# Edge-gated graph neural network layers with degree normalisation and layer norm

A Trainium2 kernel in raw Bass, and a series of changes to it. Each change is traced through the code, then its result is given.

The kernel first sorts edges by source block: the vector engine counts them, the tensor engine turns one-hot tiles into ranks in `bank_s`, and the gpsimd queue scatters payloads into `slot_table`. Each layer then runs three loops: `NODE_STEPS` projects the nodes and stores `qx_table`, `A_STEPS` gathers edge ends and computes the gates and their row sums, and `B_STEPS` adds the weighted neighbour rows into `acc`. Most work buffers come in pairs indexed by `h` or `j`, and several names are views of `p3`, `acc` or `k_weighted`. Ordering is by explicit semaphores, including between instructions of one engine, where the `Steps` class counts a chain with `mark` and `wait`. After the last layer `total` is normalised along its features and stored.

## The inputs

The reference program's inputs, by name, type and shape:

~~~text
x: float32 [12500, 64]
src: int32 [200000]
dst: int32 [200000]
L0_gnn_nb_W: float32 [3, 64, 64]
L0_gnn_nb_b: float32 [3, 64]
L0_gnn_self_W: float32 [3, 64, 64]
L0_gnn_self_b: float32 [3, 64]
L0_gnn_att1_W: float32 [3, 128, 64]
L0_gnn_att1_b: float32 [3, 64]
L0_gnn_att2_W: float32 [3, 64, 1]
L0_gnn_att2_b: float32 [3, 1]
~~~

## The kernel

This version passes the check below.

~~~python
from contextlib import ExitStack
import concourse.bass as bass
from concourse import mybir
F32 = mybir.dt.float32
BF16 = mybir.dt.bfloat16
I32 = mybir.dt.int32
ALU = mybir.AluOpType
ACT = mybir.ActivationFunctionType
AX = mybir.AxisListType
ds = bass.ds
GAMMA, ZETA = -0.45, 1.05
PARTS = 128
def ceil_div(a, b):
    return -(-a // b)
class Steps:
    def __init__(self, sem, base=0):
        self.sem, self.base, self.n = sem, base, 0
    def mark(self, instruction):
        self.n += 1
        return instruction.then_inc(self.sem, 1)
    def wait(self, engine):
        engine.wait_ge(self.sem, self.base + self.n)
def build(nc, x, src, dst, nb_W, nb_b, self_W, self_b, att1_W, att1_b, att2_W, att2_b, out):
    NODES, HID = x.shape
    EDGES = src.shape[0]
    LAYERS = nb_W.shape[0]
    U = 8
    GRP = 4
    BLOCKS = ceil_div(NODES, PARTS)
    NODE_STEPS = ceil_div(BLOCKS, 2 * GRP)
    NB = NODE_STEPS * 2 * GRP
    FULL = NODES // PARTS
    LAST = NODES - FULL * PARTS
    EC = EDGES // PARTS
    EREST = EDGES - EC * PARTS
    SORT_STEPS = ceil_div(EC + (EREST > 0), 2 * U)
    ECP = SORT_STEPS * 2 * U
    EMPTY = ECP * PARTS - EDGES
    TILES = ceil_div(EDGES + BLOCKS * (PARTS - 1), 4 * U * PARTS) * 4 * U
    A_STEPS = TILES // (2 * U)
    B_STEPS = TILES // (4 * U)
    AHEAD = 4 * U
    SLOTS = max(TILES, ceil_div(EDGES + BLOCKS * (PARTS - 1) + EMPTY, PARTS))
    NONE = BLOCKS + 1
    TABLE = NB * PARTS
    ctx = ExitStack()
    with ctx:
        def sb(name, shape, dt):
            return ctx.enter_context(nc.sbuf_tensor(name, shape, dt))
        def sem(name):
            return ctx.enter_context(nc.semaphore(name))
        def two(name):
            return [sem(f"{name}{h}") for h in range(2)]
        slot_table = nc.dram_tensor("slot_table", (PARTS * SLOTS, 2), I32, kind="Internal").ap()
        qx_table = nc.dram_tensor("qx_table", (TABLE, 2 * HID), F32, kind="Internal").ap()
        y_table = nc.dram_tensor("y_table", (TABLE, HID), F32, kind="Internal").ap()
        kept_x = nc.dram_tensor("kept_x", (A_STEPS * PARTS, U * HID), F32, kind="Internal").ap()
        iota_i = sb("iota_i", [PARTS, PARTS], I32)
        iota_b = sb("iota_b", [PARTS, PARTS], BF16)
        iota_f = sb("iota_f", [PARTS, PARTS], F32)
        part_i = sb("part_i", [PARTS, 1], I32)
        part_f = sb("part_f", [PARTS, 1], F32)
        upto = sb("upto", [PARTS, PARTS], BF16)
        after = sb("after", [PARTS, PARTS], BF16)
        before_f = sb("before_f", [PARTS, PARTS], F32)
        ident_b = sb("ident_b", [PARTS, PARTS], BF16)
        ident_f = sb("ident_f", [PARTS, PARTS], F32)
        zeros_b = sb("zeros_b", [PARTS, 512], BF16)
        ones_f = sb("ones_f", [PARTS, 1], F32)
        real_b = sb("real_b", [PARTS, 1], BF16)
        real_t = sb("real_t", [PARTS, 1], F32)
        eps = sb("eps", [PARTS, 1], F32)
        x_cur = sb("x_cur", [PARTS, NB, HID], F32)
        total = sb("total", [PARTS, NB, HID], F32)
        acc = sb("acc", [PARTS, NB, HID], F32)
        p3 = sb("p3", [PARTS, NB * 3 * HID], BF16)
        p3v = p3[:, :].rearrange("p (b s d) -> p b s d", s=3, d=HID)
        d_node = sb("d_node", [PARTS, NB], F32)
        d3 = sb("d3", [PARTS, 3, NB], BF16)
        rows_sum = sb("rows_sum", [PARTS, NB], F32)
        stat = sb("stat", [PARTS, 4, NB], F32)
        row_lo = sb("row_lo", [PARTS, TILES + AHEAD], BF16)
        col_lo = sb("col_lo", [PARTS, TILES + AHEAD], BF16)
        col_hi = sb("col_hi", [PARTS, TILES + AHEAD], BF16)
        col_id = sb("col_id", [PARTS, TILES + AHEAD], I32)
        mask = sb("mask", [PARTS, TILES + AHEAD], F32)
        block_of = sb("block_of", [1, TILES], I32)
        raw = p3[:, 0:4 * ECP].bitcast(I32).rearrange("p (w c) -> p w c", w=2)
        row_in = raw[:, 0, :]
        col_in = raw[:, 1, :]
        payload = p3[:, 4 * ECP:8 * ECP].bitcast(I32).rearrange("p (c w) -> p c w", w=2)
        bucket = p3[:, 8 * ECP:9 * ECP]
        acc_flat = acc[:, :, :].rearrange("p b d -> p (b d)")
        slots_in = acc_flat[:, 0:2 * SLOTS].bitcast(I32).rearrange("p (c w) -> p c w", w=2)
        started = acc_flat[:, 2 * SLOTS:2 * SLOTS + 256].bitcast(BF16)
        counts = acc_flat[:, 2 * SLOTS + 256:2 * SLOTS + 256 + PARTS]
        lane_hits = acc_flat[:, 2 * SLOTS + 384:2 * SLOTS + 384 + ECP // 2].bitcast(BF16)
        col_tmp = x_cur[:, :, :].rearrange("p b d -> p (b d)")[:, 0:TILES].bitcast(I32)
        w_all = sb("w_all", [HID, LAYERS, 2 * HID], F32)
        bias_all = sb("bias_all", [2 * HID, LAYERS], F32)
        a1_all = sb("a1_all", [PARTS, LAYERS, 2 * HID], F32)
        b1_all = sb("b1_all", [PARTS, LAYERS, HID], F32)
        a2_all = sb("a2_all", [PARTS, LAYERS, HID], F32)
        b2_all = sb("b2_all", [PARTS, LAYERS], F32)
        w_cur = sb("w_cur", [HID, 2 * HID], F32)
        bias_cur = sb("bias_cur", [2 * HID, 1], F32)
        a1_cur = sb("a1_cur", [PARTS, 2 * HID], F32)
        b1_cur = sb("b1_cur", [PARTS, HID], F32)
        a2_cur = sb("a2_cur", [PARTS, HID], F32)
        b2_cur = sb("b2_cur", [PARTS, 1], F32)
        def ring(name, shape, dt):
            return [sb(f"{name}{h}", shape, dt) for h in range(2)]
        onehot = ring("onehot", [PARTS, U, PARTS], BF16)
        onehot_t = ring("onehot_t", [PARTS, U, PARTS], BF16)
        index = ring("index", [PARTS, U], I32)
        pay = ring("pay", [PARTS, U, 2], I32)
        got = ring("got", [PARTS, U, 2 * HID], F32)
        hidden = ring("hidden", [PARTS, U, HID], F32)
        small = ring("small", [PARTS, 5, U], F32)
        small_i = ring("small_i", [PARTS, 3, U], I32)
        mask3 = ring("mask3", [PARTS, U, 3], BF16)
        rank_f = ring("rank_f", [PARTS, U], F32)
        junk = sb("junk", [PARTS, PARTS], F32)
        g_edge = ring("g_edge", [PARTS, 2, U], F32)
        g_weighted = sb("g_weighted", [PARTS, U, PARTS], F32)
        k_edge = ring("k_edge", [PARTS, 3, U], F32)
        k_weighted = sb("k_weighted", [PARTS, U, PARTS], F32)
        k_x = ring("k_x", [PARTS, U, HID], F32)
        k_d = sb("k_d", [PARTS, 2, U], F32)
        x_t = ring("x_t", [HID, GRP * PARTS], F32)
        f_t = [k_weighted[:, h * GRP:(h + 1) * GRP, :].rearrange("p g m -> p (g m)") for h in range(2)]
        qx = ring("qx", [PARTS, GRP, 2 * HID], F32)
        rest = [hidden[h][:, :, :].rearrange("p (w g) d -> p w g d", w=2) for h in range(2)]
        cnt = sb("cnt", [PARTS, 4], F32)
        cnt_i = sb("cnt_i", [PARTS, 2], I32)
        cnt_w = sb("cnt_w", [PARTS, PARTS], F32)
        bank = [ctx.enter_context(nc.psum_tensor(f"bank{i}", [PARTS, 512], F32)) for i in range(8)]
        bank_t = [bank[h][:, :].bitcast(BF16).rearrange("p (k m) -> p k m", k=U) for h in range(2)]
        bank_p = [bank[2 + h][:, :].rearrange("p (k d) -> p k d", k=U) for h in range(2)]
        bank_r = bank[6]
        bank_s = bank[4]
        bank_d = [[bank[4 + 2 * j + q][:, :].rearrange("p (k m) -> p k m", k=U // 2) for q in range(2)]
                  for j in range(2)]
        s_rows, s_load = sem("s_rows"), sem("s_load")
        pool_go, pe_go, dve_go, sp_go = sem("pool_go"), sem("pe_go"), sem("dve_go"), sem("sp_go")
        s_iota, s_const, s_open, s_fillsrc, s_fill = (
            sem("s_iota"), sem("s_const"), sem("s_open"), sem("s_fillsrc"), sem("s_fill"))
        s_edges_in = sem("s_edges_in")
        s_chain, s_count = sem("s_chain"), sem("s_count")
        s_hist, s_tiles, s_starts, s_blk, s_blkuse = (
            sem("s_hist"), sem("s_tiles"), sem("s_starts"), sem("s_blk"), sem("s_blkuse"))
        s_pay, s_onehot, s_rank, s_pick, s_rest, s_idx, s_scat = (
            two("s_pay"), two("s_onehot"), two("s_rank"), two("s_pick"), two("s_rest"), two("s_idx"), two("s_scat"))
        s_slot = sem("s_slot")
        s_back, s_edges = sem("s_back"), sem("s_edges")
        n_cur = sem("n_cur")
        n_x, n_xt, n_xtc, n_f, n_fc, n_pq, n_q, n_qst = (
            two("n_x"), two("n_xt"), two("n_xtc"), two("n_f"), two("n_fc"), two("n_pq"), two("n_q"), two("n_qst"))
        n_ch = sem("n_ch")
        a_idx, a_got, a_kept, a_onehot, a_tr, a_trc, a_p, a_add, a_sum, a_sig, a_m3, a_row = (
            two("a_idx"), two("a_got"), sem("a_kept"), two("a_onehot"), two("a_tr"), two("a_trc"), two("a_p"),
            two("a_add"), two("a_sum"), two("a_sig"), two("a_m3"), two("a_row"))
        a_ch = sem("a_ch")
        m_rows, m_ch, m_sqrt, m_d, m_y, m_yst = (
            sem("m_rows"), sem("m_ch"), sem("m_sqrt"), sem("m_d"), sem("m_y"), sem("m_yst"))
        g_idx, g_edges, g_got, g_w, g_o, g_acc = (
            two("g_idx"), two("g_edges"), two("g_got"), sem("g_w"), two("g_o"), sem("g_acc"))
        k_edges, k_xin, k_onehot, k_tr, k_trc, k_w, k_o, k_acc = (
            two("k_edges"), two("k_xin"), two("k_onehot"), two("k_tr"), two("k_trc"), sem("k_w"), two("k_o"),
            sem("k_acc"))
        k_rows = [two("k_rows_a"), two("k_rows_b")]
        k_sel = [two("k_sel_a"), two("k_sel_b")]
        b_ch, b_add = sem("b_ch"), sem("b_add")
        l_end = sem("l_end")
        f_ch, f_sqrt, f_out, f_done = sem("f_ch"), sem("f_sqrt"), sem("f_out"), sem("f_done")
        ROW_LOADS = 16 * (1 + (EREST > 0))
        loads = [0]
        GOT = 16 * U
        block = ctx.enter_context(nc.Block())
        @block.sync
        def _(sp):
            def load(to, of):
                loads[0] += 16
                sp.dma_start(to, of).then_inc(s_load, 16)
            sp.wait_ge(s_open, 1)
            for to, of, signal in ((row_in, src, s_rows), (col_in, dst, s_load)):
                sp.dma_start(to[:, 0:EC], of[0:EC * PARTS].rearrange("(p c) -> p c", c=EC)).then_inc(signal, 16)
                if EREST:
                    sp.dma_start(to[0:EREST, EC:EC + 1],
                                 of[EC * PARTS:EDGES].rearrange("(p c) -> p c", c=1)).then_inc(signal, 16)
            loads[0] += ROW_LOADS
            sp.wait_ge(s_fillsrc, 1)
            sp.dma_start(slot_table.rearrange("(p c) w -> p c w", c=SLOTS), slots_in).then_inc(s_fill, 16)
            load(total[:, 0:FULL, :], x[0:FULL * PARTS, :].rearrange("(b p) d -> p b d", p=PARTS))
            if LAST:
                load(total[0:LAST, FULL, :], x[FULL * PARTS:NODES, :])
            load(w_all[:, :, 0:HID], nb_W.rearrange("l k m -> k l m"))
            load(w_all[:, :, HID:2 * HID], self_W.rearrange("l k m -> k l m"))
            load(a1_all[0:HID, :, 0:HID], att1_W[:, 0:HID, :].rearrange("l k m -> k l m"))
            load(a1_all[HID:2 * HID, :, HID:2 * HID], att1_W[:, HID:2 * HID, :].rearrange("l k m -> k l m"))
            with nc.allow_non_contiguous_dma(reason="a few hundred biases"):
                for l in range(LAYERS):
                    load(bias_all[0:HID, l:l + 1], nb_b[l].rearrange("(p c) -> p c", c=1))
                    load(bias_all[HID:2 * HID, l:l + 1], self_b[l].rearrange("(p c) -> p c", c=1))
            load(b1_all[:, :, :], att1_b.partition_broadcast(PARTS))
            load(a2_all[:, :, :], att2_W.rearrange("l k o -> l (k o)").partition_broadcast(PARTS))
            load(b2_all[:, :], att2_b.rearrange("l o -> (l o)").partition_broadcast(PARTS))
            for h in range(2):
                sp.wait_ge(s_scat[h], GOT * SORT_STEPS)
            sp.dma_start(slots_in, slot_table.rearrange("(p c) w -> p c w", c=SLOTS)).then_inc(s_back, 16)
            with sp.Fori(0, LAYERS) as l:
                with sp.Fori(0, NODE_STEPS) as b:
                    for h in range(2):
                        sp.wait_ge(n_q[h], l * NODE_STEPS + b + 1)
                        sp.dma_start(qx_table[ds((b * 2 + h) * (GRP * PARTS), GRP * PARTS), :]
                                     .rearrange("(g p) d -> p g d", p=PARTS), qx[h][:, :, :]).then_inc(n_qst[h], 16)
                with sp.Fori(0, A_STEPS) as b:
                    sp.wait_ge(a_got[1], (l * A_STEPS + b + 1) * GOT)
                    sp.dma_start(kept_x[ds(b * PARTS, PARTS), :].rearrange("p (k d) -> p k d", k=U),
                                 got[1][:, :, HID:2 * HID]).then_inc(a_kept, 16)
                sp.wait_ge(m_y, l + 1)
                sp.dma_start(y_table.rearrange("(b p) d -> p b d", p=PARTS), x_cur[:, :, :]).then_inc(m_yst, 16)
                sp.wait_ge(a_kept, (l + 1) * (16 * A_STEPS))
                sp.sem_inc(sp_go, 1)
                with sp.Fori(0, B_STEPS) as b:
                    for j in range(2):
                        sp.wait_ge(k_o[j], l * B_STEPS + b)
                        sp.dma_start(k_x[j][:, :, :], kept_x[ds((b * 2 + j) * PARTS, PARTS), :]
                                     .rearrange("p (k d) -> p k d", k=U)).then_inc(k_xin[j], 16)
            sp.wait_ge(f_out, 1)
            sp.dma_start(out[0:FULL * PARTS, :].rearrange("(b p) d -> p b d", p=PARTS),
                         total[:, 0:FULL, :]).then_inc(f_done, 16)
            if LAST:
                sp.dma_start(out[FULL * PARTS:NODES, :], total[0:LAST, FULL, :]).then_inc(f_done, 16)
            sp.wait_ge(f_done, 16 * (1 + (LAST > 0)))
        @block.gpsimd
        def _(pool):
            pool.iota(iota_i[:, :], [[1, PARTS]], base=0, channel_multiplier=0).then_inc(s_iota, 1)
            pool.iota(part_i[:, :], [[0, 1]], base=0, channel_multiplier=1).then_inc(s_iota, 1)
            pool.wait_ge(s_fill, 16)
            with pool.Fori(0, SORT_STEPS) as g:
                for h in range(2):
                    pool.wait_ge(s_pay[h], g + 1)
                    pool.wait_ge(s_idx[h], g + 1)
                    pool.sem_inc(pool_go, 1)
                    for k in range(U):
                        pool.indirect_dma_start(
                            slot_table, bass.IndirectOffsetOnAxis(ap=index[h][:, k:k + 1], axis=0),
                            pay[h][:, k, :], None).then_inc(s_scat[h], 16)
            with pool.Fori(0, LAYERS) as l:
                pool.wait_ge(n_cur, l + 1)
                pool.sem_inc(pool_go, 1)
                with pool.Fori(0, NODE_STEPS) as b:
                    n = l * NODE_STEPS + b
                    for h in range(2):
                        pool.wait_ge(n_qst[h], n * 16)
                        pool.sem_inc(pool_go, 1)
                        pool.tensor_copy(qx[h][:, :, HID:2 * HID],
                                         x_cur[:, ds((b * 2 + h) * GRP, GRP), :]).then_inc(n_x[h], 1)
                for h in range(2):
                    pool.wait_ge(n_qst[h], (l + 1) * (16 * NODE_STEPS))
                pool.sem_inc(pool_go, 1)
                with pool.Fori(0, A_STEPS) as b:
                    g = l * A_STEPS + b
                    for h in range(2):
                        pool.wait_ge(a_idx[h], l * (A_STEPS + 1) + b + 1)
                        pool.wait_ge(a_add[h], g)
                        if h == 1:
                            pool.wait_ge(a_kept, g * 16)
                        pool.sem_inc(pool_go, 1)
                        for k in range(U):
                            pool.indirect_dma_start(
                                got[h][:, k, :], None, qx_table,
                                bass.IndirectOffsetOnAxis(ap=index[h][:, k:k + 1], axis=0)
                            ).then_inc(a_got[h], 16)
                pool.wait_ge(a_kept, (l + 1) * (16 * A_STEPS))
                pool.wait_ge(m_yst, (l + 1) * 16)
                pool.sem_inc(pool_go, 1)
                with pool.Fori(0, B_STEPS) as b:
                    for j in range(2):
                        pool.wait_ge(g_idx[j], l * (B_STEPS + 1) + b + 1)
                        pool.wait_ge(g_o[j], l * B_STEPS + b)
                        pool.sem_inc(pool_go, 1)
                        for k in range(U):
                            pool.indirect_dma_start(
                                got[j][:, k, 0:HID], None, y_table,
                                bass.IndirectOffsetOnAxis(ap=index[j][:, k:k + 1], axis=0)
                            ).then_inc(g_got[j], 16)
        @block.tensor
        def _(pe):
            mm = nc.tensor.matmul
            turn = nc.tensor.transpose
            def plus(to, lhsT, rhs):
                return mm(to, lhsT, rhs, start=False, stop=True, skip_group_check=True)
            pe.wait_ge(s_const, 1)
            pe.wait_ge(s_count, BLOCKS)
            mm(bank[5][:, 0:1], counts, ones_f[:, :], start=True, stop=True).then_inc(s_hist, 1)
            pe.wait_ge(s_tiles, 1)
            mm(bank[7][:, 0:1], before_f[:, :], cnt[:, 1:2], start=True, stop=True).then_inc(s_starts, 1)
            mm(bank_s[:, 0:PARTS], cnt_w[:, :], before_f[:, :], start=True, stop=True, skip_group_check=True)
            with pe.Fori(0, SORT_STEPS) as g:
                for h in range(2):
                    pe.wait_ge(s_onehot[h], g + 1)
                    for k in range(U):
                        plus(bank_s[:, 0:PARTS], upto[:, :], onehot[h][:, k, :]).then_inc(s_rank[h], 1)
                        pe.wait_ge(s_pick[h], g * U + (k + 1))
                        plus(bank_s[:, 0:PARTS], after[:, :], onehot[h][:, k, :]).then_inc(s_rest[h], 1)
            for c, at in enumerate(range(0, TILES, 512)):
                w = min(512, TILES - at)
                pe.wait_ge(s_blk, c + 1)
                mm(bank[5][0:1, 0:w], real_b[:, :], started[:, 0:w], start=True, stop=True).then_inc(s_blkuse, 1)
            pe.wait_ge(s_edges, 1)
            blk = [pe.alloc_register(f"pe_blk{k}") for k in range(U)]
            with pe.Fori(0, LAYERS) as l:
                pe.wait_ge(n_cur, l + 1)
                pe.sem_inc(pe_go, 1)
                with pe.Fori(0, NODE_STEPS) as b:
                    n = l * NODE_STEPS + b
                    for h in range(2):
                        pe.wait_ge(n_x[h], n + 1)
                        pe.sem_inc(pe_go, 1)
                        for i in range(GRP):
                            last = turn(bank[h][0:HID, i * PARTS:(i + 1) * PARTS], qx[h][:, i, HID:2 * HID],
                                        ident_f[:, :])
                        last.then_inc(n_xt[h], 1)
                    for h in range(2):
                        pe.wait_ge(n_xtc[h], n + 1)
                        mm(bank[2 + h][:, :], w_cur[:, :], x_t[h][:, :], start=True, stop=True).then_inc(n_f[h], 1)
                    for h in range(2):
                        pe.wait_ge(n_fc[h], n + 1)
                        pe.wait_ge(n_q[h], n)
                        for i in range(GRP):
                            last = mm(bank[4 + h][:, i * PARTS:(i + 1) * PARTS], f_t[h][:, i * PARTS:(i + 1) * PARTS],
                                      a1_cur[:, :], start=True, stop=True)
                        last.then_inc(n_pq[h], 1)
                mm(bank_r[:, :], zeros_b[:, 0:PARTS], zeros_b[:, :], start=True, stop=True, skip_group_check=True)
                with pe.Fori(0, A_STEPS) as b:
                    g = l * A_STEPS + b
                    for h in range(2):
                        pe.load(blk, block_of[0:1, ds((b * 2 + h) * U, U)])
                        at = [pe.snap(r, min_val=0, max_val=BLOCKS - 1) for r in blk]
                        pe.wait_ge(a_onehot[h], g + 1)
                        for k in range(U):
                            last = turn(bank_t[h][:, k, :], onehot[h][:, k, :], ident_b[:, :])
                        last.then_inc(a_tr[h], 1)
                        pe.wait_ge(a_trc[h], g + 1)
                        pe.wait_ge(a_add[h], g)
                        for k in range(U):
                            for s in range(3):
                                last = mm(bank_p[h][:, k, :], onehot_t[h][:, k, :],
                                          p3v[:, ds(at[k], 1), s, :].rearrange("p o d -> p (o d)"),
                                          start=(s == 0), stop=(s == 2))
                        last.then_inc(a_p[h], 1)
                        pe.wait_ge(a_m3[h], g + 1)
                        for k in range(U):
                            last = plus(bank_r[:, ds(at[k] * 4, 3)], onehot[h][:, k, :], mask3[h][:, k, :])
                        last.then_inc(a_row[h], 1)
                plus(bank_r[:, 0:4], zeros_b[:, 0:PARTS], zeros_b[:, 0:4]).then_inc(m_rows, 1)
                def turn_columns(j, n):
                    pe.wait_ge(k_onehot[j], n)
                    for k in range(U):
                        last = turn(bank_t[j][:, k, :], onehot[j][:, k, :], ident_b[:, :])
                    last.then_inc(k_tr[j], 1)
                turn_columns(0, l * (B_STEPS + 1) + 1)
                with pe.Fori(0, B_STEPS) as b:
                    g = l * B_STEPS + b
                    for j in range(2):
                        used = [l * (B_STEPS + 1) + b, g]
                        pe.wait_ge(k_trc[j], used[j] + 1)
                        for q in range(2):
                            pe.wait_ge(k_sel[j][q], g)
                            for k in range(U // 2):
                                for s in range(3):
                                    last = mm(bank_d[j][q][:, k, 0:NB], onehot_t[j][:, q * (U // 2) + k, :],
                                              d3[:, s, :], start=(s == 0), stop=(s == 2))
                            last.then_inc(k_rows[j][q], 1)
                        turn_columns(1 - j, [g, l * (B_STEPS + 1) + b + 1][j] + 1)
                        pe.wait_ge(k_w, g * 2 + (j + 1))
                        pe.wait_ge(k_xin[j], (g + 1) * 16)
                        for k in range(U):
                            last = mm(bank_p[0][:, k, :], k_weighted[:, k, :], k_x[j][:, k, :], start=True, stop=True)
                        last.then_inc(k_o[j], 1)
                        pe.wait_ge(g_w, g * 2 + (j + 1))
                        pe.wait_ge(g_got[j], (g + 1) * GOT)
                        for k in range(U):
                            last = mm(bank_p[1][:, k, :], g_weighted[:, k, :], got[j][:, k, 0:HID],
                                      start=True, stop=True)
                        last.then_inc(g_o[j], 1)
                pe.wait_ge(k_trc[0], (l + 1) * (B_STEPS + 1))
                pe.sem_inc(pe_go, 1)
        @block.scalar
        def _(act):
            a = nc.scalar
            act.wait_ge(s_edges_in, 1)
            with act.Fori(0, SORT_STEPS) as g:
                for h in range(2):
                    act.wait_ge(s_scat[h], g * GOT)
                    a.copy(pay[h][:, :, :], payload[:, ds((g * 2 + h) * U, U), :]).then_inc(s_pay[h], 1)
            act.wait_ge(s_edges, 1)
            with act.Fori(0, LAYERS) as l:
                with act.Fori(0, NODE_STEPS) as b:
                    n = l * NODE_STEPS + b
                    for h in range(2):
                        act.wait_ge(n_xt[h], n + 1)
                        a.copy(x_t[h][:, :], bank[h][0:HID, :]).then_inc(n_xtc[h], 1)
                    for h in range(2):
                        act.wait_ge(n_f[h], n + 1)
                        act.wait_ge(n_pq[h], n)
                        a.activation(f_t[h], bank[2 + h][:, :], ACT.Relu, bias=bias_cur[:, :]).then_inc(n_fc[h], 1)
                for h in range(2):
                    act.wait_ge(g_idx[h], l * (B_STEPS + 1))
                    a.copy(index[h][:, :], col_id[:, h * U:(h + 1) * U]).then_inc(a_idx[h], 1)
                with act.Fori(0, A_STEPS) as b:
                    g = l * A_STEPS + b
                    for h in range(2):
                        act.wait_ge(a_tr[h], g + 1)
                        act.wait_ge(a_p[h], g)
                        a.copy(onehot_t[h][:, :, :], bank_t[h]).then_inc(a_trc[h], 1)
                        act.wait_ge(a_sum[h], g + 1)
                        a.activation(small[h][:, 1, :], small[h][:, 0, :], ACT.Sigmoid,
                                     bias=b2_cur[:, :]).then_inc(a_sig[h], 1)
                        act.wait_ge(a_got[h], (g + 1) * GOT)
                        a.copy(index[h][:, :], col_id[:, ds((b * 2 + 2 + h) * U, U)]).then_inc(a_idx[h], 1)
                act.wait_ge(m_ch, l * 8 + 2)
                a.activation(stat[:, 0, :], rows_sum[:, :], ACT.Sqrt).then_inc(m_sqrt, 1)
                def gather_edges(j, at):
                    a.copy(index[j][:, :], col_id[:, ds(at, U)]).then_inc(g_idx[j], 1)
                    a.copy(g_edge[j][:, 0, :], row_lo[:, ds(at, U)])
                    a.copy(g_edge[j][:, 1, :], mask[:, ds(at, U)]).then_inc(g_edges[j], 1)
                def look_edges(j, at):
                    a.copy(k_edge[j][:, 0, :], row_lo[:, ds(at, U)])
                    a.copy(k_edge[j][:, 1, :], mask[:, ds(at, U)])
                    a.copy(k_edge[j][:, 2, :], col_hi[:, ds(at, U)]).then_inc(k_edges[j], 1)
                def turned(j, n, g):
                    act.wait_ge(k_tr[j], n)
                    act.wait_ge(k_rows[j][1], g)
                    a.copy(onehot_t[j][:, :, :], bank_t[j]).then_inc(k_trc[j], 1)
                for j in range(2):
                    act.wait_ge(a_idx[j], (l + 1) * (A_STEPS + 1))
                    act.wait_ge(g_edges[j], l * (B_STEPS + 1))
                    act.wait_ge(k_edges[j], l * (B_STEPS + 1))
                    gather_edges(j, 2 * j * U)
                    look_edges(j, (2 * j + 1) * U)
                turned(0, l * (B_STEPS + 1) + 1, l * B_STEPS)
                with act.Fori(0, B_STEPS) as b:
                    g = l * B_STEPS + b
                    for j in range(2):
                        turned(1 - j, [g, l * (B_STEPS + 1) + b + 1][j] + 1, g + j)
                        act.wait_ge(k_w, g * 2 + (j + 1))
                        look_edges(j, (b * 4 + (2 * j + 5)) * U)
                        act.wait_ge(g_w, g * 2 + (j + 1))
                        act.wait_ge(g_got[j], (g + 1) * GOT)
                        gather_edges(j, (b * 4 + (2 * j + 4)) * U)
            act.wait_ge(f_ch, 5)
            a.activation(stat[:, 2, :], stat[:, 1, :], ACT.Sqrt, bias=eps[:, :], scale=1.0 / HID).then_inc(f_sqrt, 1)
        @block.vector
        def _(dve):
            v = nc.vector
            c = Steps(s_chain)
            shift = PARTS.bit_length() - 1
            def link(instruction, steps=None):
                (steps or c).mark(instruction)
                (steps or c).wait(dve)
            v.memset(row_in[:, EC:ECP], NONE * PARTS)
            v.memset(col_in[:, EC:ECP], 0)
            v.memset(total[:, FULL:NB, :], 0.0)
            v.memset(a1_all[:, :, :], 0.0).then_inc(s_open, 1)
            v.memset(slots_in[:, :, 0], PARTS)
            v.memset(slots_in[:, :, 1], 0).then_inc(s_fillsrc, 1)
            v.memset(zeros_b[:, :], 0.0)
            v.memset(ones_f[:, :], 1.0)
            v.memset(eps[:, :], 1e-5)
            v.memset(counts, 0.0)
            for edges in (row_lo, col_lo, col_hi, col_id, mask):
                v.memset(edges[:, TILES:TILES + AHEAD], 0)
            dve.wait_ge(s_iota, 2)
            v.tensor_copy(iota_b[:, :], iota_i[:, :])
            v.tensor_copy(iota_f[:, :], iota_i[:, :])
            link(v.tensor_copy(part_f[:, :], part_i[:, :]))
            v.tensor_scalar(upto[:, :], iota_f[:, :], part_f[:, :], None, ALU.is_ge)
            v.tensor_scalar(after[:, :], iota_f[:, :], part_f[:, :], None, ALU.is_lt)
            v.tensor_scalar(before_f[:, :], iota_f[:, :], part_f[:, :], None, ALU.is_gt)
            v.tensor_scalar(ident_b[:, :], iota_f[:, :], part_f[:, :], None, ALU.is_equal)
            v.tensor_scalar(ident_f[:, :], iota_f[:, :], part_f[:, :], None, ALU.is_equal)
            link(v.tensor_scalar(real_t[:, :], part_f[:, :], 0.5, None, ALU.is_gt))
            v.scalar_tensor_tensor(out=real_b[:, :], in0=part_f[:, :], scalar=float(BLOCKS) - 0.5,
                                   in1=real_t[:, :], op0=ALU.is_lt, op1=ALU.mult).then_inc(s_const, 1)
            dve.wait_ge(s_rows, ROW_LOADS)
            v.tensor_scalar(payload[:, :, 0], row_in, PARTS - 1, None, ALU.bitwise_and)
            link(v.tensor_scalar(row_in, row_in, shift, None, ALU.logical_shift_right))
            link(v.tensor_copy(bucket, row_in))
            with dve.Fori(0, BLOCKS) as b:
                v.tensor_scalar(lane_hits, bucket, iota_f[:, ds(b, 1)], 0.0, ALU.is_equal, ALU.add,
                                accum_out=counts[:, ds(b, 1)]).then_inc(s_count, 1)
                dve.wait_ge(s_count, b + 1)
            dve.wait_ge(s_load, loads[0])
            v.tensor_copy(payload[:, :, 1], col_in)
            link(v.tensor_scalar(row_in, row_in, NONE, None, ALU.is_equal))
            v.scalar_tensor_tensor(out=payload[:, :, 0], in0=row_in, scalar=float(PARTS), in1=payload[:, :, 0],
                                   op0=ALU.mult, op1=ALU.add).then_inc(s_edges_in, 1)
            dve.wait_ge(s_hist, 1)
            link(v.tensor_scalar(cnt_i[:, 0:1], bank[5][:, 0:1], float(PARTS - 1), None, ALU.add))
            link(v.tensor_scalar(cnt_i[:, 1:2], cnt_i[:, 0:1], shift, None, ALU.logical_shift_right))
            link(v.tensor_copy(cnt[:, 1:2], cnt_i[:, 1:2]))
            link(v.tensor_scalar(cnt[:, 2:3], cnt[:, 1:2], float(PARTS), None, ALU.mult))
            v.tensor_copy(cnt_w[:, :], cnt[:, 2:3].to_broadcast([PARTS, PARTS])).then_inc(s_tiles, 1)
            def build_onehot(to, of):
                wide = [PARTS, U, PARTS]
                return v.tensor_tensor(to[:, :, :], iota_b[:, :].unsqueeze(1).to_broadcast(wide),
                                       of.unsqueeze(2).to_broadcast(wide), ALU.is_equal)
            with dve.Fori(0, SORT_STEPS) as g:
                for h in range(2):
                    dve.wait_ge(s_rest[h], g * U)
                    build_onehot(onehot[h], bucket[:, ds((g * 2 + h) * U, U)]).then_inc(s_onehot[h], 1)
                    dve.wait_ge(s_onehot[h], g + 1)
                    for k in range(U):
                        dve.wait_ge(s_rank[h], g * U + (k + 1))
                        v.tensor_tensor_reduce(out=junk[:, :], in0=bank_s[:, 0:PARTS], in1=onehot[h][:, k, :],
                                               scale=1.0, scalar=0.0, op0=ALU.mult, op1=ALU.add,
                                               accum_out=rank_f[h][:, k:k + 1]).then_inc(s_pick[h], 1)
                    dve.wait_ge(s_pick[h], (g + 1) * U)
                    e = Steps(s_slot, (g * 2 + h) * 2)
                    i = small_i[h]
                    link(v.tensor_scalar(i[:, 0, :], rank_f[h][:, :], -1.0, None, ALU.add), e)
                    v.tensor_scalar(i[:, 1, :], i[:, 0, :], PARTS - 1, None, ALU.bitwise_and)
                    link(v.tensor_scalar(i[:, 2, :], i[:, 0, :], shift, None, ALU.logical_shift_right), e)
                    dve.wait_ge(s_scat[h], g * GOT)
                    v.scalar_tensor_tensor(out=index[h][:, :], in0=i[:, 1, :], scalar=float(SLOTS),
                                           in1=i[:, 2, :], op0=ALU.mult, op1=ALU.add).then_inc(s_idx[h], 1)
            dve.wait_ge(s_starts, 1)
            link(v.tensor_copy(cnt[:, 3:4], bank[7][:, 0:1]))
            for n, at in enumerate(range(0, TILES, 512)):
                w = min(512, TILES - at)
                for q in range(0, w, PARTS):
                    m = min(PARTS, w - q)
                    last = v.tensor_scalar(started[:, q:q + m], iota_f[:, 0:m], float(at + q), cnt[:, 3:4],
                                           ALU.add, ALU.is_ge)
                last.then_inc(s_blk, 1)
                dve.wait_ge(s_blkuse, n + 1)
                link(v.tensor_copy(block_of[0:1, at:at + w], bank[5][0:1, 0:w]))
            link(v.tensor_scalar(total[:, :, :], total[:, :, :], 2.0, None, ALU.mult))
            dve.wait_ge(s_back, 16)
            slot_col = slots_in[:, 0:TILES, 1]
            v.tensor_copy(row_lo[:, 0:TILES], slots_in[:, 0:TILES, 0])
            v.tensor_copy(col_id[:, 0:TILES], slot_col)
            link(v.tensor_scalar(col_tmp, slot_col, shift, None, ALU.logical_shift_right))
            link(v.tensor_copy(col_hi[:, 0:TILES], col_tmp))
            link(v.tensor_scalar(col_tmp, slot_col, PARTS - 1, None, ALU.bitwise_and))
            link(v.tensor_copy(col_lo[:, 0:TILES], col_tmp))
            v.tensor_scalar(x_cur[:, :, :], total[:, :, :], 0.5, None, ALU.mult).then_inc(s_edges, 1)
            dve.wait_ge(s_edges, 1)
            blk = [dve.alloc_register(f"dve_blk{k}") for k in range(U)]
            with dve.Fori(0, LAYERS) as l:
                for cur, every in ((w_cur, w_all), (a1_cur, a1_all), (b1_cur, b1_all), (a2_cur, a2_all)):
                    v.tensor_copy(cur[:, :], every[:, ds(l, 1), :].rearrange("p o d -> p (o d)"))
                v.tensor_copy(bias_cur[:, :], bias_all[:, ds(l, 1)])
                v.tensor_copy(b2_cur[:, :], b2_all[:, ds(l, 1)]).then_inc(n_cur, 1)
                dve.wait_ge(n_cur, l + 1)
                dve.sem_inc(dve_go, 1)
                with dve.Fori(0, NODE_STEPS) as b:
                    n = l * NODE_STEPS + b
                    for h in range(2):
                        e = Steps(n_ch, (n * 2 + h) * 5)
                        part = p3v[:, ds((b * 2 + h) * GRP, GRP), :, :]
                        both = bank[4 + h][:, :].rearrange("p (g d) -> p g d", g=GRP)
                        dve.wait_ge(n_pq[h], n + 1)
                        e.mark(v.tensor_tensor(rest[h][:, 0], both[:, :, 0:HID],
                                               b1_cur[:, :].unsqueeze(1).to_broadcast([PARTS, GRP, HID]), ALU.add))
                        dve.wait_ge(n_qst[h], n * 16)
                        v.tensor_copy(qx[h][:, :, 0:HID], both[:, :, HID:2 * HID]).then_inc(n_q[h], 1)
                        e.wait(dve)
                        link(v.tensor_copy(part[:, :, 0, :], rest[h][:, 0]), e)
                        link(v.tensor_tensor(rest[h][:, 1], rest[h][:, 0], part[:, :, 0, :],
                                             ALU.subtract), e)
                        link(v.tensor_copy(part[:, :, 1, :], rest[h][:, 1]), e)
                        e.mark(v.tensor_tensor(part[:, :, 2, :], rest[h][:, 1], part[:, :, 1, :], ALU.subtract))
                with dve.Fori(0, A_STEPS) as b:
                    g = l * A_STEPS + b
                    for h in range(2):
                        at = (b * 2 + h) * U
                        e = Steps(a_ch, (g * 2 + h) * 6)
                        sm, m3 = small[h], mask3[h]
                        dve.wait_ge(a_row[h], g)
                        build_onehot(onehot[h], row_lo[:, ds(at, U)]).then_inc(a_onehot[h], 1)
                        dve.wait_ge(a_p[h], g + 1)
                        dve.wait_ge(a_got[h], (g + 1) * GOT)
                        v.tensor_tensor(hidden[h][:, :, :], bank_p[h], got[h][:, :, 0:HID], ALU.add).then_inc(a_add[h], 1)
                        dve.wait_ge(a_add[h], g + 1)
                        link(v.scalar_tensor_tensor(out=hidden[h][:, :, :], in0=hidden[h][:, :, :], scalar=0.0,
                                                    in1=a2_cur[:, :].unsqueeze(1).to_broadcast([PARTS, U, HID]),
                                                    op0=ALU.max, op1=ALU.mult), e)
                        v.tensor_reduce(sm[:, 0, :], hidden[h][:, :, :], AX.X, ALU.add).then_inc(a_sum[h], 1)
                        dve.wait_ge(a_sig[h], g + 1)
                        link(v.tensor_scalar(sm[:, 2, :], sm[:, 1, :], ZETA - GAMMA, GAMMA, ALU.mult, ALU.add), e)
                        link(v.tensor_scalar(sm[:, 3, :], sm[:, 2, :], 0.0, 1.0, ALU.max, ALU.min), e)
                        v.tensor_copy(mask[:, ds(at, U)], sm[:, 3, :])
                        link(v.tensor_copy(m3[:, :, 0], sm[:, 3, :]), e)
                        link(v.tensor_tensor(sm[:, 4, :], sm[:, 3, :], m3[:, :, 0], ALU.subtract), e)
                        link(v.tensor_copy(m3[:, :, 1], sm[:, 4, :]), e)
                        v.tensor_tensor(m3[:, :, 2], sm[:, 4, :], m3[:, :, 1], ALU.subtract).then_inc(a_m3[h], 1)
                e = Steps(m_ch, l * 8)
                dve.wait_ge(m_rows, l + 1)
                sums = bank_r[:, 0:4 * NB].rearrange("p (b s) -> p b s", s=4)
                link(v.tensor_reduce(rows_sum[:, :], sums[:, :, 0:3], AX.X, ALU.add), e)
                e.mark(v.tensor_scalar(rows_sum[:, :], rows_sum[:, :], 1e-6, None, ALU.add))
                dve.wait_ge(m_sqrt, l + 1)
                link(v.reciprocal(stat[:, 1, :], stat[:, 0, :]), e)
                link(v.tensor_scalar(d_node[:, :], stat[:, 1, :], 10.0, None, ALU.min), e)
                d_wide = d_node[:, :].unsqueeze(2).to_broadcast([PARTS, NB, HID])
                v.tensor_tensor(x_cur[:, :, :], x_cur[:, :, :], d_wide, ALU.mult).then_inc(m_y, 1)
                link(v.tensor_copy(d3[:, 0, :], d_node[:, :]), e)
                link(v.tensor_tensor(stat[:, 2, :], d_node[:, :], d3[:, 0, :], ALU.subtract), e)
                link(v.tensor_copy(d3[:, 1, :], stat[:, 2, :]), e)
                v.tensor_tensor(d3[:, 2, :], stat[:, 2, :], d3[:, 1, :], ALU.subtract).then_inc(m_d, 1)
                e.mark(v.memset(acc[:, :, :], 0.0))
                def look_onehot(j, at, used):
                    dve.wait_ge(k_tr[j], used)
                    build_onehot(onehot[j], col_lo[:, ds(at, U)]).then_inc(k_onehot[j], 1)
                look_onehot(0, U, l * (B_STEPS + 1))
                e.wait(dve)
                dve.sem_inc(dve_go, 1)
                with dve.Fori(0, B_STEPS) as b:
                    g = l * B_STEPS + b
                    for j in range(2):
                        w = Steps(b_ch, g * 2 + j)
                        look_onehot(1 - j, (b * 4 + (2 * j + 3)) * U, [g, l * (B_STEPS + 1) + b + 1][j])
                        dve.wait_ge(k_edges[j], l * (B_STEPS + 1) + b + 1)
                        for q in range(2):
                            dve.wait_ge(k_rows[j][q], g + 1)
                            for k in range(U // 2):
                                i = q * (U // 2) + k
                                last = v.scalar_tensor_tensor(
                                    out=k_weighted[:, i, 0:NB], in0=iota_b[:, 0:NB], scalar=k_edge[j][:, 2, i:i + 1],
                                    in1=bank_d[j][q][:, k, 0:NB], op0=ALU.is_equal, op1=ALU.mult,
                                    accum_out=k_d[:, 0, i:i + 1])
                            last.then_inc(k_sel[j][q], 1)
                        dve.wait_ge(k_sel[j][1], g + 1)
                        link(v.tensor_tensor(k_d[:, 1, :], k_d[:, 0, :], k_edge[j][:, 1, :], ALU.mult), w)
                        for k in range(U):
                            last = v.tensor_scalar(k_weighted[:, k, :], iota_f[:, :], k_edge[j][:, 0, k:k + 1],
                                                   k_d[:, 1, k:k + 1], ALU.is_equal, ALU.mult)
                        last.then_inc(k_w, 1)
                        dve.wait_ge(g_edges[j], l * (B_STEPS + 1) + b + 1)
                        for k in range(U):
                            last = v.tensor_scalar(g_weighted[:, k, :], iota_f[:, :], g_edge[j][:, 0, k:k + 1],
                                                   g_edge[j][:, 1, k:k + 1], ALU.is_equal, ALU.mult)
                        last.then_inc(g_w, 1)
                        for n, (summed, signal) in enumerate(((k_o[j], k_acc), (g_o[j], g_acc))):
                            dve.load(blk, block_of[0:1, ds((b * 4 + (2 * j + 1 - n)) * U, U)])
                            at = [dve.snap(r, min_val=0, max_val=BLOCKS - 1) for r in blk]
                            dve.wait_ge(summed, g + 1)
                            for k in range(U):
                                one = acc[:, ds(at[k], 1), :].rearrange("p o d -> p (o d)")
                                v.tensor_tensor(one, one, bank_p[n][:, k, :], ALU.add).then_inc(b_add, 1)
                                dve.wait_ge(b_add, (g * 2 + j) * (2 * U) + (n * U + k + 1))
                dve.wait_ge(k_tr[0], (l + 1) * (B_STEPS + 1))
                dve.wait_ge(m_yst, (l + 1) * 16)
                v.tensor_tensor(x_cur[:, :, :], acc[:, :, :], d_wide, ALU.mult).then_inc(l_end, 1)
                dve.wait_ge(l_end, l * 2 + 1)
                v.tensor_tensor(total[:, :, :], total[:, :, :], x_cur[:, :, :], ALU.add).then_inc(l_end, 1)
                dve.wait_ge(l_end, l * 2 + 2)
            e = Steps(f_ch)
            wide = [PARTS, NB, HID]
            link(v.tensor_reduce(stat[:, 0, :], total[:, :, :], AX.X, ALU.add), e)
            link(v.tensor_scalar(stat[:, 3, :], stat[:, 0, :], 1.0 / HID, None, ALU.mult), e)
            link(v.tensor_tensor(total[:, :, :], total[:, :, :], stat[:, 3, :].unsqueeze(2).to_broadcast(wide),
                                 ALU.subtract), e)
            link(v.tensor_tensor(acc[:, :, :], total[:, :, :], total[:, :, :], ALU.mult), e)
            link(v.tensor_reduce(stat[:, 1, :], acc[:, :, :], AX.X, ALU.add), e)
            dve.wait_ge(f_sqrt, 1)
            link(v.reciprocal(stat[:, 0, :], stat[:, 2, :]), e)
            v.tensor_tensor(total[:, :, :], total[:, :, :], stat[:, 0, :].unsqueeze(2).to_broadcast(wide),
                            ALU.mult).then_inc(f_out, 1)
NAMES = {"x": "x", "src": "src", "dst": "dst", "L0_gnn_nb_W": "nb_W", "L0_gnn_nb_b": "nb_b",
         "L0_gnn_self_W": "self_W", "L0_gnn_self_b": "self_b", "L0_gnn_att1_W": "att1_W",
         "L0_gnn_att1_b": "att1_b", "L0_gnn_att2_W": "att2_W", "L0_gnn_att2_b": "att2_b"}
def kernel(**inputs):
    import numpy as np
    import concourse.bacc as bacc
    from concourse.bass_utils import run_bass_kernel_spmd
    nc = bacc.Bacc("TRN2", target_bir_lowering=False, num_devices=1)
    arrays, args = {}, {}
    for name, arg in NAMES.items():
        a = np.ascontiguousarray(inputs[name])
        arrays[f"in_{arg}"] = a
        args[arg] = nc.dram_tensor(f"in_{arg}", a.shape, mybir.dt.from_np(a.dtype), kind="ExternalInput").ap()
    shape = inputs["x"].shape
    args["out"] = nc.dram_tensor("out_0", shape, F32, kind="ExternalOutput").ap()
    build(nc, **args)
    r = run_bass_kernel_spmd(nc, [arrays], core_ids=[0])
    return r.results[0]["out_0"]
~~~

## The check

Each version is built for the chip and then run in the instruction-level simulator with its race detector on. The run must end, and the outputs must be finite and agree with the reference within bounds. A version can fail by a data race (a PSUM bank conflict among them), a semaphore race, a deadlock, NaN or inf, wrong values, a read of memory that it has not written, or a refusal by the build. The simulator fills memory that was never written with NaN and refuses most reads of bytes that still belong to an earlier tile.

## Change 1, to the kernel above

~~~diff
--- before.py
+++ after.py
@@ -533,8 +533,8 @@
                 w = min(512, TILES - at)
                 for q in range(0, w, PARTS):
                     m = min(PARTS, w - q)
-                    last = v.tensor_scalar(started[:, q:q + m], iota_f[:, 0:m], float(at + q), cnt[:, 3:4],
-                                           ALU.add, ALU.is_ge)
+                    link(v.tensor_scalar(junk[:, 0:m], iota_f[:, 0:m], float(at + q), None, ALU.add))
+                    last = v.tensor_scalar(started[:, q:q + m], junk[:, 0:m], cnt[:, 3:4], None, ALU.is_ge)
                 last.then_inc(s_blk, 1)
                 dve.wait_ge(s_blkuse, n + 1)
                 link(v.tensor_copy(block_of[0:1, at:at + w], bank[5][0:1, 0:w]))
~~~

The single `tensor_scalar` that fills `started` is split in two, with the shifted iota first written to `junk` under a `link` and then compared against `cnt[:, 3:4]`. Two things are to be checked: whether each rewrite of `junk` comes after the previous comparison has read it, and whether `s_blk` on the last comparison still covers every slice of `started` that the matmul reads.

In the `q` loop, `link` writes `junk[:, 0:m]`, raises `s_chain` and waits for that count, so the write has landed before the comparison reads it. The comparison itself raises a semaphore only when it is the last of its chunk. A 512-column chunk runs `q` = 0, 128, 256, 384. At `q = 128` the new `junk` write covers the columns that the comparison of `q = 0` reads. The newest count the vector engine has waited for belongs to the earlier `junk` write, one instruction before that comparison. The read and the rewrite are therefore joined by no semaphore, which the race detector reports as a write after an unfinished read. The Trainium skill's VectorE page measures same-engine staleness for a read after a write; in this direction the breach is of the check's rule.

`last.then_inc(s_blk, 1)` sits on the fourth comparison, and VectorE's queue is strict FIFO, so it covers the three slices before it. `pe.wait_ge(s_blk, c + 1)` precedes the matmul, so that place holds. The race on `junk` inside a chunk decides.

Verdict: it fails with a data race.

Result: the version failed with a data race.

~~~text
RaceCondition: Single-core race (core 0)
WRITE(junk) without proper synchronization with prior op READ(junk) which is DVE instruction #4253, but this WRITE is only synchronized with DVE instructions through #4252.
Prior Instruction I-1759 : DVE TensorScalarPtr wait:S[s_chain]>=11 out=[dt.bfloat16@acc_set+6664:[[13312, 128], [1, 128]]] in=[dt.float32@junk_set:[[128, 128], [1, 128]], dt.float32@cnt_set+3:[[4, 128], [1, 1]]] op0=AluOpType.is_ge reverse0=False op1=AluOpType.bypass reverse1=False apply_transpose=False is_tensor_scalar_addr=False is_scalar_tensor_tensor=False is_tensor_tensor_scan=False negate_second_output=False 
[cut]
~~~

## Change 2, to the kernel above

~~~diff
--- before.py
+++ after.py
@@ -221,7 +221,6 @@
                 sp.wait_ge(m_y, l + 1)
                 sp.dma_start(y_table.rearrange("(b p) d -> p b d", p=PARTS), x_cur[:, :, :]).then_inc(m_yst, 16)
                 sp.wait_ge(a_kept, (l + 1) * (16 * A_STEPS))
-                sp.sem_inc(sp_go, 1)
                 with sp.Fori(0, B_STEPS) as b:
                     for j in range(2):
                         sp.wait_ge(k_o[j], l * B_STEPS + b)
@@ -406,9 +405,8 @@
                     for h in range(2):
                         act.wait_ge(n_f[h], n + 1)
                         act.wait_ge(n_pq[h], n)
-                        a.activation(f_t[h], bank[2 + h][:, :], ACT.Relu, bias=bias_cur[:, :]).then_inc(n_fc[h], 1)
+                        a.activation(f_t[h][:, :], bank[2 + h][:, :], ACT.Relu, bias=bias_cur[:, :]).then_inc(n_fc[h], 1)
                 for h in range(2):
-                    act.wait_ge(g_idx[h], l * (B_STEPS + 1))
                     a.copy(index[h][:, :], col_id[:, h * U:(h + 1) * U]).then_inc(a_idx[h], 1)
                 with act.Fori(0, A_STEPS) as b:
                     g = l * A_STEPS + b
~~~

The increment of `sp_go` and the scalar engine's `g_idx[h]` wait before the first `index[h]` copy are removed, and `f_t[h]` is written as `f_t[h][:, :]`. Two things are to be checked: whether the `index[h]` copy stays ordered after every earlier write and gather of `index[h]`, and whether the `k_x` loads stay behind the `a_kept` wait without `sp_go`.

At layer 0 the removed wait asked for 0, and `act.wait_ge(s_edges, 1)` puts the copy behind the sort's writes and scatters of `index`. In later layers each rewrite in the `B_STEPS` loop follows `act.wait_ge(g_got[j], (g + 1) * GOT)`, with `GOT` = 128, so all eight gathers have landed. What remains is the scalar engine's own last `gather_edges` copy.

Before the new copy, the node loop waits `act.wait_ge(n_f[h], n + 1)`. The matmul raising `n_f[h]` waited for `n_xtc[h]`, which the scalar engine's `x_t[h]` copy of this layer raises on completion. ScalarE's queue is strict FIFO, so that completion stands behind the old `index` write. The round trip orders both halves. `f_t[h][:, :]` names all of the two-dimensional view `f_t[h]`.

On the sync queue, `sp.wait_ge(a_kept, (l + 1) * (16 * A_STEPS))` directly precedes the loop of `k_x` loads. Each store of `kept_x` adds 16, so the full total means every store landed. `sp_go` was only raised, and the wait itself holds the sequencer before the loads.

Verdict: it passes the check.

Result: the version passed the check.

## Change 3, to the kernel above

~~~diff
--- before.py
+++ after.py
@@ -630,7 +630,7 @@
                             for k in range(U // 2):
                                 i = q * (U // 2) + k
                                 last = v.scalar_tensor_tensor(
-                                    out=k_weighted[:, i, 0:NB], in0=iota_b[:, 0:NB], scalar=k_edge[j][:, 2, i:i + 1],
+                                    out=junk[:, 0:NB], in0=iota_b[:, 0:NB], scalar=k_edge[j][:, 2, i:i + 1],
                                     in1=bank_d[j][q][:, k, 0:NB], op0=ALU.is_equal, op1=ALU.mult,
                                     accum_out=k_d[:, 0, i:i + 1])
                             last.then_inc(k_sel[j][q], 1)
~~~

The elementwise output of the `scalar_tensor_tensor` that fills `k_d[:, 0, :]` goes to `junk[:, 0:NB]`, shared by all `i`, in place of `k_weighted[:, i, 0:NB]`. Two things are to be checked: whether successive writes of the same `junk` bytes are ordered as the check requires, and whether `k_sel[j][q]` on the last instruction still covers every column of `k_d` read afterwards.

For each `q` the loop `for k in range(U // 2)` issues four `scalar_tensor_tensor` instructions. Each wrote its own row `k_weighted[:, i, 0:NB]`; now all four write `junk[:, 0:NB]`. One wait, `dve.wait_ge(k_rows[j][q], g + 1)`, stands before the four, and `last.then_inc(k_sel[j][q], 1)` follows the fourth. Between `k = 0` and `k = 1` the vector engine meets no semaphore that the first instruction raises, so the second rewrites the same bytes while the first write still counts as open. In the sort, rewrites of `junk` are separated: `dve.wait_ge(s_rank[h], g * U + (k + 1))` depends on the previous `s_pick[h]`. Here the race detector reports a write after write at the second instruction. `junk` is only ever an output, so a chip would lose nothing; the check's rule is broken.

`accum_out=k_d[:, 0, i:i + 1]` fills eight separate columns. VectorE's queue is strict FIFO, and `dve.wait_ge(k_sel[j][1], g + 1)` waits for the eighth instruction before `k_d[:, 0, :]` is read. That place holds, and the version fails on `junk`.

Verdict: it fails with a data race.

Result: the version failed with a data race.

~~~text
RaceCondition: Single-core race (core 0)
WRITE(junk) without proper synchronization with prior op WRITE(junk) which is DVE instruction #6739, but this WRITE is only synchronized with DVE instructions through #6737.
Prior Instruction I-2125 : DVE TensorScalarPtr wait:S[k_rows_a0]>=R[DVE_tmp_2122] out=[dt.float32@junk_set:[[128, 128], [1, 104]], dt.float32@k_d_set:[[16, 128], [1, 1]]] in=[dt.bfloat16@iota_b_set:[[128, 128], [1, 104]], dt.float32@k_edge0_set+16:[[24, 128], [1, 1]], dt.float32@bank4_set:[[512, 128], [1, 104]]] op0=AluOpType.is_equal reverse0=False op1=AluOpType.mult reverse1=False apply_transpose=False is_tensor_scalar_addr=False is_scalar_tensor_tensor=True is_tensor_tensor_scan=False negate_second_output=False 
[cut]
~~~

## Change 4, to the kernel above

~~~diff
--- before.py
+++ after.py
@@ -492,7 +492,6 @@
             with dve.Fori(0, BLOCKS) as b:
                 v.tensor_scalar(lane_hits, bucket, iota_f[:, ds(b, 1)], 0.0, ALU.is_equal, ALU.add,
                                 accum_out=counts[:, ds(b, 1)]).then_inc(s_count, 1)
-                dve.wait_ge(s_count, b + 1)
             dve.wait_ge(s_load, loads[0])
             v.tensor_copy(payload[:, :, 1], col_in)
             link(v.tensor_scalar(row_in, row_in, NONE, None, ALU.is_equal))
~~~

The vector engine no longer waits on `s_count` after each `tensor_scalar` of the loop that counts the edges of every block. Two things are to be checked: whether successive writes of `lane_hits` are ordered as the check requires without that wait, and whether the tensor engine's wait for `s_count` to reach `BLOCKS` alone ensures that every column of `counts` has landed before its matmul.

Each trip of `dve.Fori(0, BLOCKS)` runs one `tensor_scalar` with two outputs: the whole of `lane_hits`, a view of `acc` that does not move with `b`, and `accum_out=counts[:, ds(b, 1)]`. Its `.then_inc(s_count, 1)` fires on completion, and the deleted line made the vector engine wait for it before the next trip. Now, when trip 1 begins, the newest completion the vector engine has waited for is `link(v.tensor_copy(bucket, row_in))`, in front of the loop. Trip 0 and trip 1 write identical `lane_hits` bytes with no semaphore wait between them. The race detector takes this as a write after an open write. `lane_hits` is only an output, so on a chip the overwritten bytes would harm nothing; the breach is of the check's rule.

The columns of `counts` differ from trip to trip. `BLOCKS` trips raise `s_count` by one each, so `pe.wait_ge(s_count, BLOCKS)` passes only after every one has completed, and the matmul reads landed columns. That place holds; the version fails at the second trip's write of `lane_hits`.

Verdict: it fails with a data race.

Result: the version failed with a data race.

~~~text
RaceCondition: Single-core race (core 0)
WRITE(acc) without proper synchronization with prior op WRITE(acc) which is DVE instruction #29, but this WRITE is only synchronized with DVE instructions through #28.
Prior Instruction I-1612 : DVE TensorScalarPtr out=[dt.bfloat16@acc_set+7432:[[13312, 128], [1, 1568]], dt.float32@acc_set:R[DVE_tmp_1610][[6656, 128], [1, 1]]] in=[dt.bfloat16@p3_set+12544:[[19968, 128], [1, 1568]], dt.float32@iota_f_set:R[DVE_tmp_1615][[128, 128], [1, 1]], 0] op0=AluOpType.is_equal reverse0=False op1=AluOpType.add reverse1=False apply_transpose=False is_tensor_scalar_addr=False is_scalar_tensor_tensor=False is_tensor_tensor_scan=False negate_second_output=False  update:S[s_count]++1
[cut]
~~~
